# A change to a kernel

A Trainium2 kernel in raw Bass. Each change is traced through the code before it is run; then its result is given, and at the end why.

## The inputs

From the reference program:

~~~python
kernel_name = 'mk_vit_tower_d2_tok_img1024_r4_e45bf7'
~~~

The reference program's inputs, by name, type and shape:

~~~text
x: float32 [32, 3, 96, 96]
L0_tok_W_lin: float32 [256, 768]
L0_tok_b_lin: float32 [256]
L0_tok_class_token: float32 [1, 1, 256]
L0_tok_position_embeddings: float32 [1, 37, 256]
L0_attn_wq: float32 [16, 64, 256]
L0_attn_wk: float32 [16, 64, 256]
L0_attn_wv: float32 [16, 64, 256]
L0_attn_wo: float32 [256, 1024]
L0_ffn_w1: float32 [256, 1024]
L0_ffn_b1: float32 [1024]
L0_ffn_w2: float32 [1024, 256]
L0_ffn_b2: float32 [256]
L1_attn_Wq: float32 [256, 1024]
L1_attn_Wk: float32 [256, 1024]
L1_attn_Wv: float32 [256, 1024]
L1_attn_Wo: float32 [1024, 256]
L1_attn_bo: float32 [256]
L1_ffn_gate_weight: float32 [8, 256]
L1_ffn_w1: float32 [8, 1024, 256]
L1_ffn_b1: float32 [8, 1024]
L1_ffn_w2: float32 [8, 256, 1024]
L1_ffn_b2: float32 [8, 256]
~~~

## The kernel

This version passes the check below. Parts that the changes do not touch are left out, as marked.

~~~python
from contextlib import ExitStack
import concourse.bass as bass
from concourse import mybir
F32 = mybir.dt.float32
F32R = mybir.dt.float32r
BF16 = mybir.dt.bfloat16
I32 = mybir.dt.int32
ALU = mybir.AluOpType
ACT = mybir.ActivationFunctionType
AX_X = mybir.AxisListType.X
P = 128
B, C, IMG, PATCH = 32, 3, 96, 16
SIDE = IMG // PATCH
TOK = SIDE * SIDE + 1
D = 256
KD = D // P
KF = C * PATCH * PATCH // P
HEADS, DH = 16, 64
HD = HEADS * DH
KO = HD // P
FF = 1024
KH = FF // P
E = 8
TOPK = 4 * 256 * 6
NLOG = B * TOK * E
GI = 3
GW = GI * TOK + 1
MASK_ROWS = TOK + GI
NG = -(-B // GI)
NTOK = [min(GI, B - g * GI) * TOK for g in range(NG)]
T = (NG - 1) * GW + NTOK[-1]
GC = 3
CW = GC * GW
NC = -(-NG // GC)
# ... lines 35 to 40 stand in the diff
NUNIT = len(UNITS)
LAST = [max(u for u in range(NUNIT) if UNITS[u][0] == c) for c in range(NC)]
LN_ORDER = [(0, 0)] + [(i + n, j) for i in (0, 2) for c in range(NC) for n, j in ((0, c + 1), (1, c - 1))
# ... lines 44 to 46 left out
UNIT = 256.0
# ... lines 48 to 51 left out
BL = 32
# ... lines 53 to 59 left out
S_B1M = S_B2F + KD
# ... lines 61 to 63 left out
SPLITS = 4
NP = KH * NC // 2
PIECE = KD * 1024
WSLOTS = 4
def vit_tower(nc, x, w_lin, weights, small, ident_in, mask_in, b1_in, out):
    with ExitStack() as ctx:
        def sb(name, shape, dt=F32):
            return ctx.enter_context(nc.sbuf_tensor(name, shape, dt))
        def sem(name):
            return ctx.enter_context(nc.semaphore(name))
# ... lines 74 to 77 left out
        hid = sb("hid", [P, 2, 2, KH * CW], F32R)
# ... lines 79 to 82 left out
        probs = sb("probs", [P, 4, QH * GW])
        probsT = sb("probsT", [P, 2, QH * GW])
        xc = sb("xc", [P, KD, CW])
        sq = sb("sq", [P, KD, CW])
        rs = sb("rs", [P, CW])
# ... lines 88 to 96 stand in the diff
        masku = sb("masku", [P, GW], BF16)
        mean_w = sb("mean_w", [P, P])
        c_eps = sb("c_eps", [P, 1])
        c_magic = sb("c_magic", [P, 2])
        c_knot0 = sb("c_knot0", [P, 1])
# ... lines 102 to 112 left out
        logits, keys, below, gates = (probsT[:, 0, i * NG * E:(i + 1) * NG * E] for i in range(4))
        maskf = probsT[:, 1, 0:3 * GW].rearrange("p (l n) -> p l n", l=3)
        b1row = probs[0:BL + 1, :, :].rearrange("p s n -> p (s n)")[:, 0:FF]
        bank = {n: ctx.enter_context(nc.psum_tensor(n, [P, 512], F32))
                for n in ("D0", "D1", "S0", "S1", "T0", "T1", "O0", "O1")}
        BD = [bank["D0"], bank["D1"]]
        BS = [bank["S0"], bank["S1"]]
        BT = [bank["T0"], bank["T1"]]
        BO = [bank["O0"], bank["O1"]]
        BH = BD + BS
        BJ = BD + [BO[1]]
        BLN = BT[1]
        small_in = sem("small_in")
        mats_in = sem("mats_in")
        raw_in = [sem("raw_in0"), sem("raw_in1")]
        patch_in = [sem(f"patch_in{n}") for n in range(NC - 1)]
# ... lines 129 to 136 stand in the diff
        b1_ready = sem("b1_ready")
        emb_mm = sem("emb_mm")
# ... lines 139 to 146 left out
        qk_mm = [sem(f"qk_mm{n}") for n in range(2)]
        qk_act = [sem(f"qk_act{n}") for n in range(2)]
        v_mm = [sem(f"v_mm{n}") for n in range(2)]
# ... lines 150 to 160 left out
        out_mm = [sem(f"out_mm{n}") for n in range(2)]
        h_attn = [sem(f"h_attn{n}") for n in range(2)]
        ff1_mm = sem("ff1_mm")
# ... lines 164 to 177 left out
        h_ff = sem("h_ff")
        log_mm = sem("log_mm")
# ... lines 180 to 185 stand in the diff
        m_gelu = sem("m_gelu")
        m_high = sem("m_high")
        m_hid = sem("m_hid")
        m2_mm = sem("m2_mm")
        m_y = sem("m_y")
        h_moe = sem("h_moe")
# ... lines 192 to 197 stand in the diff
            return 1 if i > W2_FF else 0
# ... lines 199 to 207 stand in the diff
            if i < FIRST_W:
                c = i - 1
                return [hid[:, c % 2, k, 0:KF * CHUNKS[c][1]] for k in range(2)]
            return [wslot[:, slot(i - FIRST_W), k, :] for k in range(2)]
        def piece_raw(i):
            if 2 <= i <= 3:
                n = KF * CW
                return work[:, :, :].rearrange("p m n -> p (m n)")[:, (i - 2) * n:(i - 2) * n + piece_size(i)]
            if i == 4:
                return vbuf[:, :, :].rearrange("p s n -> p (s n)")[:, 0:piece_size(i)]
            return raw[:, ring(i) % 2, 0:piece_size(i)]
# ... lines 219 to 224 left out
        def piece_size(i):
            return KF * D if i == 0 else KF * CHUNKS[i - 1][1] if i < FIRST_W else PIECE
        def place_free(i):
            if i < FIRST_W:
                return (emb_mm, KD * (i - 2)) if i >= 3 else None
            j = i - FIRST_W
# ... lines 231 to 239 stand in the diff
        def weight(j, k, width):
            return wslot[:, slot(j), k, :].rearrange("p (a n) -> p a n", n=width)
        def wait_weight(eng, j):
            eng.wait_ge(*piece_split(FIRST_W + j))
# ... lines 244 to 263 left out
        def moe_add(pool, e, c, dc):
            a, w = MCHUNKS[c]
            j = (e * NC + c) * KD + dc
            pool.wait_ge(m_y, j + 1)
            if j >= KD * NC:
                pool.wait_ge(h_moe, j - KD * NC + 1)
            nc.gpsimd.tensor_tensor(h[:, dc, a:a + w], h[:, dc, a:a + w], moe_y(j)[:, 0:w],
                                    ALU.add).then_inc(h_moe, 1)
# ... lines 272 to 285 stand in the diff
            return work[:, 4 + j % 4, :]
        def moe_gate(e, c):
            return work[:, 8 + (e % 2) * NC + c, :]
        def heads_out(k, c, half, a, nt):
            m = QH * half
            return hid[:, c % 2, k, :].rearrange("p (m n) -> p m n", n=CW)[:, m:m + QH, a:a + nt]
        def out_pair(nt):
            return BO[0][:, 0:QH * GW].rearrange("p (m n) -> p m n", n=GW)[:, :, 0:nt]
# ... lines 294 to 299 stand in the diff
        def qk_blocks(u):
            if u >= NUNIT:
# ... lines 302 to 342 left out
        def _(sp):
            for i in range(NPIECE):
                if i == W2_FF:
                    sp.dma_start(w2f[:, :], weights[i - FIRST_W]).then_inc(w2_in, 16)
                    continue
                if i == FIRST_W or i == FIRST_W + 1:
                    sp.wait_ge(*piece_split(i - FIRST_W))
                elif i > FIRST_W + 1:
                    sp.wait_ge(*piece_split(i - 3 if i - 2 <= W2_FF < i else i - 2))
# ... lines 352 to 362 left out
                if i == 1:
                    sp.dma_start(prm[:, :], small).then_inc(small_in, 16)
                    sp.dma_start(ident[:, :], ident_in).then_inc(mats_in, 16)
# ... lines 366 to 368 left out
            for c, (a, w) in enumerate(MCHUNKS):
                sp.wait_ge(h_moe, KD * NC * (E - 1) + KD * (c + 1))
                sp.dma_start(out[:, :, a:a + w], h[:, :, a:a + w]).then_inc(stored, 16)
            sp.wait_ge(stored, 16 * NC)
        @block.gpsimd
# ... lines 374 to 380 stand in the diff
            nc.gpsimd.memset(c_knot0[:, :], -MAGIC / UNIT).then_inc(consts, 1)
            nc.gpsimd.memset(c_knot1[:, :], (KNOT - MAGIC) / UNIT).then_inc(consts, 1)
            def split(i):
# ... lines 384 to 395 stand in the diff
                    pr = probs[0:nt, q % 4, :].rearrange("p (h n) -> p h n", h=QH)[:, :, 0:nt]
# ... lines 397 to 422 stand in the diff
                    for dc in range(KD):
                        moe_add(pool, e, c, dc)
        def split_products(pe, psum, w, xs, n, last_sem, between=None, first=True):
            k = 0
            for i in range(n):
                (wh, wl), (xh, xl) = w(i), xs(i)
                for a, b in ((wh, xh), (wh, xl), (wl, xh)):
                    mm = pe.matmul(psum, a, b, start=(first and k == 0), stop=(k == 3 * n - 1))
# ... lines 431 to 433 left out
            mm.then_inc(last_sem, 1)
        @block.tensor
        def _(pe):
# ... lines 437 to 452 left out
            def mean(n, c):
# ... lines 454 to 458 left out
                for k in range(KD):
                    mm = pe.matmul(BLN[:, 0:w], mean_w[:, :], h[:, k, a:a + w],
                                   start=(k == 0), stop=(k == KD - 1))
                mm.then_inc(ln_mean[n], 1)
            def variance(n, c):
                a, w = CHUNKS[c]
                pe.wait_ge(ln_sq[n], c + 1)
                for k in range(KD):
                    mm = pe.matmul(BLN[:, 0:w], mean_w[:, :], sq[:, k, 0:w],
                                   start=(k == 0), stop=(k == KD - 1))
                mm.then_inc(ln_var[n], 1)
            def attention(l, n):
# ... lines 471 to 474 left out
                def project_qk(i):
                    c, row = i // 16, qk_row(i)
# ... lines 477 to 496 left out
                def scores(u):
                    c, half, g = UNITS[u]
                    nt, a = NTOK[g], g * GW - CHUNKS[c][0]
# ... lines 500 to 511 left out
                    for i in range(QH):
                        for r in range(2):
                            m = QH * half + i
                            rows = slice(r * DH, (r + 1) * DH)
                            mm = pe.matmul(BS[r][0:nt, i * GW:i * GW + nt],
                                           work[rows, m, a:a + nt], work[rows, KO + m, a:a + nt],
                                           start=False, stop=(i == QH - 1), skip_group_check=True)
                    mm.then_inc(s_mm[l], 1)
                def transposes(q):
                    nt = NTOK[UNITS[q // 2][2]]
# ... lines 522 to 524 left out
                    for i in range(QH):
                        mm = pe.transpose(BT[0][0:nt, i * GW:i * GW + nt],
                                          probs[0:nt, q % 4, i * GW:i * GW + nt], ident[0:nt, 0:nt])
                    mm.then_inc(t_mm[l], 1)
                def values(u):
                    c, half, g = UNITS[u]
                    nt = NTOK[g]
# ... lines 532 to 535 left out
                    for i in range(QH):
                        for r in range(2):
                            k = 2 * i + r
                            mm = pe.matmul(BO[0][r * DH:(r + 1) * DH, i * GW:i * GW + nt],
                                           v_half(u)[0:nt, k * DH:(k + 1) * DH],
                                           probsT[0:nt, r, i * GW:i * GW + nt], start=True, stop=True,
                                           skip_group_check=True)
                    mm.then_inc(o_mm[l], 1)
# ... lines 544 to 582 left out
            pe.wait_ge(consts, 1)
# ... lines 584 to 588 left out
            def ff_up(c):
                a, w = CHUNKS[c]
                pe.wait_ge(ln_out[1], c + 1)
                if c == 0:
                    wait_weight(pe, W_FF)
                for m in range(KH):
                    s = KH * c + m
                    if s >= 4:
                        pe.wait_ge(ff_t, s - 3)
# ... lines 598 to 604 stand in the diff
                    if c == 0 and m == 1:
                        mean(1, 3)
# ... lines 607 to 614 left out
            def ff_down(c):
# ... lines 616 to 619 left out
                for dc in range(KD):
# ... lines 621 to 623 left out
                    for i in range(KH):
                        mm = pe.matmul(BO[dc][:, 0:w], w2[:, i, dc * P:(dc + 1) * P],
                                       work[:, KH * (c % 2) + i, 0:w], start=(i == 0), stop=(i == KH - 1))
                    mm.then_inc(ff2_mm, 1)
# ... lines 628 to 644 left out
            def moe_up(e, c):
                a, w = MCHUNKS[c]
                if c == 0:
                    wait_weight(pe, W_MOE + 2 * e)
                if e == 0:
                    pe.wait_ge(ln_out[3], c + 1)
# ... lines 651 to 657 stand in the diff
                                   lambda i: [weight(W_MOE + 2 * e, k, FF)[:, i, m * P:(m + 1) * P] for k in range(2)],
                                   lambda i: normed(i, slice(a, a + w)), KD, m1_mm)
                    if s == 1:
# ... lines 661 to 683 stand in the diff
                pe.wait_ge(m_hid, KH * (j + 1))
                if c == 0:
                    wait_weight(pe, W_MOE + 2 * e + 1)
                for dc in range(KD):
                    if j >= 1:
                        pe.wait_ge(m_y, KD * (j - 1) + dc + 1)
                    split_products(pe, BO[dc][:, 0:w],
                                   lambda i: [weight(W_MOE + 2 * e + 1, k, D)[:, i, dc * P:(dc + 1) * P]
# ... lines 692 to 697 stand in the diff
            for n, (e, c) in enumerate(steps):
                moe_up(e, c)
                if n == 0:
# ... lines 701 to 709 stand in the diff
        @block.scalar
        def _(act):
            def high_part(i):
                landed(act, i)
                if place_free(i):
                    act.wait_ge(*place_free(i))
                nc.scalar.activation(piece_place(i)[0], piece_raw(i), ACT.Copy).then_inc(high_ready, 1)
# ... lines 717 to 719 left out
            act.wait_ge(consts, 8)
# ... lines 721 to 728 left out
            def inv_root(n, c):
# ... lines 730 to 734 left out
                nc.scalar.activation(rt[:, 0:w], BLN[:, 0:w], ACT.Ln,
                                     bias=c_eps[:, 0:1]).then_inc(ln_ln[n], 1)
                act.wait_ge(ln_ln[n], c + 1)
                nc.scalar.activation(rs[:, 0:w], rt[:, 0:w], ACT.Exp, scale=-0.5).then_inc(ln_rs[n], 1)
            def attention(l):
                def move_q(i):
                    w, row = CHUNKS[i // 16][1], qk_row(i)
                    act.wait_ge(qk_mm[l], i + 1)
                    nc.scalar.activation(work[:, row, 0:w], job_bank("qk", i)[:, 0:w], ACT.Copy,
                                         scale=DH ** -0.5 if row < KO else 1.0).then_inc(qk_act[l], 1)
                def exps(q):
                    nt = NTOK[UNITS[q // 2][2]]
# ... lines 747 to 749 left out
                    for i in range(QH):
                        k = QH * (q % 4) + i
                        nc.scalar.activation(probs[0:nt, q % 4, i * GW:i * GW + nt],
                                             BS[q % 2][0:nt, i * GW:i * GW + nt], ACT.Exp,
                                             bias=negmax[0:nt, k:k + 1],
                                             accum_out=sums[0:nt, k:k + 1]).then_inc(s_exp[l], 1)
                def high_out(u):
                    c, half, g = UNITS[u]
                    nt, a = NTOK[g], g * GW - CHUNKS[c][0]
                    act.wait_ge(o_mm[l], u + 1)
                    if c >= 2:
                        act.wait_ge(out_mm[l], KD * (c - 1))
                    nc.scalar.activation(heads_out(0, c, half, a, nt), out_pair(nt),
                                         ACT.Copy).then_inc(o_high[l], 1)
                for i in range(8):
                    move_q(i)
                if l == 0:
                    high_part(FIRST_W + 3)
                for u in range(NUNIT + 1):
                    blocks, due = qk_blocks(u), out_due(u)
                    if ln_due(l, u - 2):
                        inv_root(*ln_due(l, u - 2))
                    if u < NUNIT:
# ... lines 773 to 776 left out
                    n = 0 if due is not None else 1
                    for i in blocks[:n]:
                        move_q(i)
                    if u >= 1:
# ... lines 781 to 791 stand in the diff
            high_part(FIRST_W + 1)
            high_part(FIRST_W + 2)
            attention(0)
            def ff_load(s):
                v = ff_bufs(s // 2)[0][:, s % 2, :]
                act.wait_ge(ff1_mm, s + 1)
                if s // 2 >= 3:
                    act.wait_ge(ff_q, s // 2 - 2)
                nc.scalar.activation(v, BH[s % 4][:, 0:CHUNKS[s // KH][1]], ACT.Identity,
                                     bias=c_magic[:, 0:1], scale=UNIT).then_inc(ff_t, 1)
            def ff_knots(p):
# ... lines 803 to 806 left out
                nc.scalar.activation(y0, y1, ACT.Gelu, bias=c_knot0[:, 0:1], scale=1.0 / UNIT).then_inc(ff_y0, 1)
                act.wait_ge(ff_y0, p + 1)
                nc.scalar.activation(y1, y1, ACT.Gelu, bias=c_knot1[:, 0:1], scale=1.0 / UNIT).then_inc(ff_y1, 1)
            def ff_hidden(p):
# ... lines 811 to 814 left out
                nc.scalar.activation(ff_rows(p), ff_bufs(p)[2], ACT.Identity,
                                     bias=c_magic[:, 1:2]).then_inc(ff_hid, 2)
            for p in range(-1, NP + 2):
                if p >= 2:
                    ff_hidden(p - 2)
                if 0 <= p < NP:
                    ff_knots(p)
                if p + 1 < NP:
                    ff_load(2 * p + 2)
                    ff_load(2 * p + 3)
# ... lines 825 to 846 stand in the diff
                act.wait_ge(m1_mm, s + 1)
                if s == 6:
                    nc.scalar.preload_act_table_set("natural_log_exp_and_others")
                    inv_root(3, 3)
                if s in (10, 12):
                    high_part(FIRST_W + W_MOE + s // 2 - 3)
                if e >= 1 and e + 1 < E and (c, m) in ((0, 1), (1, 4)):
# ... lines 854 to 865 stand in the diff
            def tick(ins):
                done[0] += 1
                ins.then_inc(dve_line, 1)
                return done[0]
            def link(ins):
                dve.wait_ge(dve_line, tick(ins))
            dve.wait_ge(small_in, 16)
            pos = prm[:, S_POS:S_CLS].rearrange("p (k n) -> p k n", k=KD)
            for k in range(KD):
                nc.vector.tensor_scalar(addT[:, k, 1:TOK], pos[:, k, 1:TOK], prm[:, S_BLIN + k:S_BLIN + k + 1],
                                        None, ALU.add).then_inc(params, 1)
# ... lines 877 to 882 stand in the diff
            nc.vector.memset(h[:, :, 0:(NG - 1) * GW].rearrange("p k (g n) -> p k g n", n=GW)[:, :, :, GW - 1:GW],
                             0.0)
            def low_part(i):
# ... lines 886 to 891 stand in the diff
                    for g in GROUPS[c]:
                        ni = NTOK[g] // TOK
                        a = g * GW - CHUNKS[c][0]
                        ins = nc.vector.tensor_tensor(
                            h[:, dc, cols(g)].rearrange("p (i n) -> p i n", n=TOK),
                            BD[dc][:, a:a + NTOK[g]].rearrange("p (i n) -> p i n", n=TOK),
                            addT[:, dc:dc + 1, :].to_broadcast([P, ni, TOK]), ALU.add)
                    ins.then_inc(h_set, 1)
            def center(n, c):
# ... lines 901 to 906 left out
                nc.vector.tensor_tensor(xc[:, :, 0:w], h[:, :, a:a + w], mean,
                                        ALU.subtract).then_inc(ln_xc[n], 1)
            def finish(n, c):
# ... lines 910 to 920 left out
                nc.vector.tensor_tensor(xn[:, 1, :, a:a + w], x2, xn[:, 0, :, a:a + w].bitcast(F32),
                                        ALU.subtract).then_inc(ln_out[n], 1)
# ... lines 923 to 925 left out
            for c in range(NC):
# ... lines 927 to 929 left out
                    finish(0, 0)
                if c == 1:
# ... lines 932 to 937 stand in the diff
                        ins = nc.vector.tensor_copy(maskb[:, l, i, :], maskf[:, l, :])
                ins.then_inc(masks, 1)
                dve.wait_ge(emb_mm, KD * NC)
                nc.vector.memset(
                    hid[:, :, :, :].rearrange("p s k (m n) -> p (s k m) n", n=GW)[:, :, GW - 1:GW].bitcast(F32), 0.0)
                dve.wait_ge(consts, 8)
                for row in (0, BL):
                    nc.vector.tensor_copy(b1r[row:row + 1, :], b1row[row:row + 1, :]).then_inc(b1_ready, 1)
                dve.wait_ge(b1_ready, 2)
                low = b1r[BL:BL + 1, :]
                nc.vector.tensor_tensor(low, b1row[BL:BL + 1, :], low.bitcast(F32), ALU.subtract).then_inc(b1_ready, 1)
            def attention(l):
                def move_v(u):
                    c, half, g = UNITS[u]
                    dve.wait_ge(v_mm[l], u + 1)
                    if u >= 4:
                        dve.wait_ge(o_mm[l], u - 3)
                    nc.vector.tensor_copy(v_half(u)[0:NTOK[g], :], job_bank("v", u)[0:NTOK[g], :]).then_inc(v_dve[l], 1)
                def row_max(q):
                    nt = NTOK[UNITS[q // 2][2]]
# ... lines 958 to 963 left out
                def invert_sums(q):
                    nt, k = NTOK[UNITS[q // 2][2]], QH * (q % 4)
                    dve.wait_ge(s_exp[l], QH * (q + 1))
                    nc.vector.reciprocal(rsum[0:nt, k:k + QH], sums[0:nt, k:k + QH]).then_inc(s_inv[l], 1)
                def move_t(q):
                    nt = NTOK[UNITS[q // 2][2]]
# ... lines 970 to 976 left out
                def low_out(u):
                    c, half, g = UNITS[u]
                    nt, a = NTOK[g], g * GW - CHUNKS[c][0]
                    dve.wait_ge(o_high[l], u + 1)
                    nc.vector.tensor_tensor(heads_out(1, c, half, a, nt), out_pair(nt),
                                            heads_out(0, c, half, a, nt).bitcast(F32),
                                            ALU.subtract).then_inc(o_low[l], 1)
                def add_out(c, dc):
                    a, w = CHUNKS[c]
                    dve.wait_ge(out_mm[l], KD * c + dc + 1)
                    ps = job_bank("out", KD * c + dc)
                    if l == 0:
                        ins = nc.vector.tensor_tensor(h[:, dc, a:a + w], ps[:, 0:w], h[:, dc, a:a + w], ALU.add)
                    else:
                        ins = nc.vector.scalar_tensor_tensor(
                            h[:, dc, a:a + w], ps[:, 0:w], prm[:, S_BO + dc:S_BO + dc + 1],
                            h[:, dc, a:a + w], ALU.add, ALU.add)
# ... lines 994 to 999 stand in the diff
                        row_max(2 * u)
                    if 0 <= u - 1 < NUNIT:
                        move_t(2 * u - 2)
                    if u < NUNIT:
# ... lines 1004 to 1013 left out
                    if due is not None:
                        add_out(due, 0)
                    if 0 <= u - 1 < NUNIT:
                        low_out(u - 1)
                    if due is not None:
# ... lines 1019 to 1024 stand in the diff
                dve.wait_ge(ff_t, 2 * p + 2)
                if p >= 3:
# ... lines 1027 to 1034 left out
            def ff_slope(p):
                v, y1, y0 = ff_bufs(p)
                dve.wait_ge(ff_y1, p + 1)
                nc.vector.tensor_tensor(y1, y1, y0, ALU.subtract).then_inc(ff_dy, 1)
            def ff_line(p):
# ... lines 1040 to 1042 left out
                nc.vector.scalar_tensor_tensor(v, v, MAGIC, dy, ALU.subtract, ALU.mult).then_inc(ff_lin, 1)
# ... lines 1044 to 1062 left out
            for p in range(NP + 2):
# ... lines 1064 to 1077 left out
                if KH <= p < NP and p % (KH // 2) == 0:
                    ff_out(2 * p // KH - 2)
                if p == 3 * KH // 2:
# ... lines 1081 to 1090 stand in the diff
            full = (NG - 1) * E
            def start_search():
                dve.wait_ge(log_mm, NG)
                link(nc.vector.tensor_copy(logits[0:NTOK[0], 0:full], BO[0][0:NTOK[0], 0:full]))
                link(nc.vector.tensor_copy(logits[0:NTOK[-1], full:], BO[0][0:NTOK[-1], full:NG * E]))
# ... lines 1096 to 1123 left out
            def gate():
                link(nc.vector.tensor_scalar(kth[:, :], found[:, :].bitcast(F32), sign[:, 0:1], None, ALU.mult))
                link(nc.vector.scalar_tensor_tensor(gates[0:NTOK[0], 0:full], logits[0:NTOK[0], 0:full],
                                                    kth[0:NTOK[0], 0:1], logits[0:NTOK[0], 0:full],
                                                    ALU.is_ge, ALU.mult))
# ... lines 1129 to 1145 stand in the diff
            def moe_out1(e, c, dc):
                w = MCHUNKS[c][1]
                j = (e * NC + c) * KD + dc
                dve.wait_ge(m2_mm, j + 1)
                if e == 0:
                    nc.vector.tensor_scalar(moe_y0(j)[:, 0:w], BO[dc][:, 0:w],
# ... lines 1152 to 1166 stand in the diff
                    start_search()
                if m % 2 == 0 and 1 <= n <= 4:
                    search(8 * (n - 1) + m // 2)
                if m == KH - 1 and 1 <= n <= 4:
                    for i in range(4, 8):
                        search(8 * (n - 1) + i)
                        if i % 2:
                            moe_out1(*steps[n - 1], (i - 4) // 2)
# ... lines 1175 to 1181 stand in the diff
def layout(i):
    import numpy as np
    def rows(a):
# ... lines 1185 to 1232 left out
~~~

## The check

Each version is built for the chip and then run in the instruction-level simulator with its race detector on. The run must end, and the outputs must be finite and agree with the reference within bounds. A version can fail by a data race, a semaphore race, a deadlock, NaN or inf, wrong values, a read of memory that it has not written, or a refusal by the build. The simulator fills memory that was never written with NaN and refuses most reads of bytes that still belong to an earlier tile.

## Change 1, to the kernel above

~~~diff
--- before.py
+++ after.py
@@ -35,6 +35,7 @@
 CHUNKS = [(c * CW, min(CW, T - c * CW)) for c in range(NC)]
 MW = 2 * -(-T // (2 * NC))
 MCHUNKS = [(c * MW, min(MW, T - c * MW)) for c in range(NC)]
+TM = GI * TOK
 GROUPS = [list(range(c * GC, min((c + 1) * GC, NG))) for c in range(NC)]
 QH = 4
 UNITS = [(c, half, g) for c in range(NC) for half in range(2) for g in GROUPS[c]]
@@ -88,9 +89,11 @@
         rt = sb("rt", [P, CW])
         prm = sb("prm", [P, S_END])
         addT = sb("addT", [P, KD, TOK])
-        b1r = sb("b1r", [P, FF], F32R)
-        ones_r = sb("ones_r", [P, CW], F32R)
+        gateT = sb("gateT", [P, NG * GW], F32R)
+        b1r = gateT[:, 0:FF]
+        one_r = sb("one_r", [P, 1], F32R)
         b2u = sb("b2u", [P, KD])
+        pick = sb("pick", [P, E], F32R)
         gateR = sb("gateR", [P, 2, KD * E], F32R)
         ident = sb("ident", [P, P])
         maskb = sb("maskb", [P, 2, QH, GW], BF16)
@@ -129,8 +132,9 @@
         high_ready = sem("high_ready")
         start_split = sem("start_split")
         pool_split = sem("pool_split")
+        dve_split = sem("dve_split")
+        dve_part = sem("dve_part")
         dve_line = sem("dve_line")
-        pool_part = sem("pool_part")
         consts = sem("consts")
         params = sem("params")
         masks = sem("masks")
@@ -180,6 +184,11 @@
         cnt_ready = sem("cnt_ready")
         cnt_mm = sem("cnt_mm")
         gates_ready = sem("gates_ready")
+        gt_zero = sem("gt_zero")
+        gt_pick = sem("gt_pick")
+        gt_mm = sem("gt_mm")
+        gt_high = sem("gt_high")
+        gt_ready = sem("gt_ready")
         gb_mm = sem("gb_mm")
         gb_act = sem("gb_act")
         m1_mm = sem("m1_mm")
@@ -192,6 +201,7 @@
         stored = sem("stored")
         FIRST_W = 1 + NC
         NSTART = FIRST_W + 1
+        LATE_W = FIRST_W + 4
         NPIECE = FIRST_W + len(weights)
         W2_FF = FIRST_W + 5
         def past(i):
@@ -199,9 +209,11 @@
         def ring(i):
             return i if i < 2 else i - 3 - past(i)
         def piece_split(i):
-            return (start_split, i + 1) if i < NSTART else (pool_split, i - NSTART + 1 - past(i))
+            if i >= LATE_W:
+                return (dve_split, i - LATE_W + 1 - past(i))
+            return (start_split, i + 1) if i < NSTART else (pool_split, i - NSTART + 1)
         def slot(j):
-            return {8: 1, 9: 0}.get(j, j % WSLOTS)
+            return (j if j < 6 else j + 3) % WSLOTS
         def piece_place(i):
             if i == 0:
                 return [wslot[:, WSLOTS - 1, k, 0:KF * D] for k in range(2)]
@@ -231,9 +243,9 @@
             if j < WSLOTS - 1:
                 return None
             return [(emb_mm, KD * NC),
-                    (qk_mm[0], 16 * NC - 4), None, (v_mm[0], NUNIT), (out_mm[0], KD * NC),
-                    (qk_mm[0], 16 * NC), (ff1_mm, KH * NC),
-                    (qk_mm[1], 16 * NC - 4), (qk_mm[1], 16 * NC), (out_mm[1], KD * NC), (v_mm[1], NUNIT),
+                    (qk_mm[0], 16 * NC - 4), None, (qk_mm[0], 16 * NC), (v_mm[0], NUNIT), (out_mm[0], KD * NC),
+                    (ff1_mm, KH * NC), (qk_mm[1], 16 * NC - 4), (qk_mm[1], 16 * NC), (v_mm[1], NUNIT),
+                    (out_mm[1], KD * NC),
                     ][j - 3] if j < 14 else ((m1_mm, m2_mm)[j % 2], (KH, KD)[j % 2] * NC * ((j - 14) // 2 + 1))
         W_QKVO = [0, 6]
         W_FF, W_MOE = 4, 10
@@ -272,14 +284,24 @@
         def moe_first(pool, j):
             c, dc = j // KD, j % KD
             a, w = MCHUNKS[c]
-            pool.wait_ge(gb_act, c + 1)
+            pool.wait_ge(gb_act, PLACE[0, c] + 1)
             pool.wait_ge(m_y, j + 1)
             y = moe_y0(j)[:, 0:w]
             nc.gpsimd.tensor_tensor(y, y, moe_gate(0, c)[:, 0:w], ALU.mult).then_inc(y0_gated, 1)
             pool.wait_ge(y0_gated, j + 1)
             nc.gpsimd.tensor_tensor(h[:, dc, a:a + w], h[:, dc, a:a + w], y, ALU.add).then_inc(h_moe, 1)
+        GT_BATCH = [range(k, min(k + 4, NG)) for k in range(0, NG, 4)]
+        SPREAD = [(e, c) for e in [1, 0] + list(range(2, E)) for c in range(NC)]
+        PLACE = {ec: i for i, ec in enumerate(SPREAD)}
+        def spread_at(e, c, m):
+            if e == 1 and c == 2:
+                return m
+            return PLACE[e, m // 2] if e >= 2 and c == 1 and m % 2 else None
         def moe_y0(j):
             return vbuf[:, j // 3, j % 3 * CW:(j % 3 + 1) * CW] if j < 6 else probs[:, j - 6, 0:CW]
+        def moe_hid(s, k):
+            j, m, w = s // KH, s % KH, MCHUNKS[s // KH % NC][1]
+            return hid[:, j % 2, k, m * CW:m * CW + w]
         def moe_g(s):
             return work[:, s % 4, :]
         def moe_y(j):
@@ -294,6 +316,8 @@
         def before(n, c):
             i = LN_ORDER.index((n, c))
             return LN_ORDER[i - 1] if i else None
+        def tail_weight(l):
+            return (FIRST_W + W_FF, FIRST_W + 6) if l == 0 else (FIRST_W + W_MOE, FIRST_W + W_MOE + 1)
         def place_in_half(u):
             c, half, g = UNITS[u]
             return GROUPS[c].index(g), len(GROUPS[c])
@@ -374,7 +398,7 @@
         def _(pool):
             nc.gpsimd.memset(mean_w[:, :], 1.0 / D).then_inc(consts, 1)
             nc.gpsimd.memset(c_eps[:, :], EPS).then_inc(consts, 1)
-            nc.gpsimd.memset(ones_r[:, :].bitcast(F32), 1.0).then_inc(consts, 1)
+            nc.gpsimd.memset(one_r[:, :].bitcast(F32), 1.0).then_inc(consts, 1)
             nc.gpsimd.memset(b1r[:, :].bitcast(F32), 0.0).then_inc(consts, 1)
             for k, value in enumerate((MAGIC, -MAGIC)):
                 nc.gpsimd.memset(c_magic[:, k:k + 1], value).then_inc(consts, 1)
@@ -384,12 +408,6 @@
                 pool.wait_ge(high_ready, i + 1 - past(i))
                 high, low = piece_place(i)
                 nc.gpsimd.tensor_tensor(low, piece_raw(i), high.bitcast(F32), ALU.subtract).then_inc(pool_split, 1)
-            def split_part(i, k):
-                pool.wait_ge(high_ready, i + 1 - past(i))
-                high, low = piece_place(i)
-                sl = slice(k * PIECE // SPLITS, (k + 1) * PIECE // SPLITS)
-                nc.gpsimd.tensor_tensor(low[:, sl], piece_raw(i)[:, sl], high.bitcast(F32)[:, sl],
-                                        ALU.subtract).then_inc(pool_split if k == SPLITS - 1 else pool_part, 1)
             def normalise(l):
                 for q in range(2 * NUNIT):
                     nt, k = NTOK[UNITS[q // 2][2]], QH * (q % 4)
@@ -397,26 +415,12 @@
                     rb = rsum[0:nt, k:k + QH].rearrange("p (h n) -> p h n", n=1).to_broadcast([nt, QH, nt])
                     pool.wait_ge(s_inv[l], q + 1)
                     nc.gpsimd.tensor_tensor(pr, pr, rb, ALU.mult).then_inc(p_norm[l], 1)
-                    k = q - (2 * NUNIT - SPLITS)
-                    if k >= 0:
-                        split_part(FIRST_W + W_QKVO[l] + 4, k)
-                if FIRST_W + W_QKVO[l] + 5 != W2_FF:
-                    for k in range(SPLITS):
-                        split_part(FIRST_W + W_QKVO[l] + 5, k)
             for i in range(NSTART, FIRST_W + W_FF):
                 split(i)
             normalise(0)
-            for k in range(3 * SPLITS):
-                split_part(FIRST_W + W_FF + 2 + k // SPLITS, k % SPLITS)
-            split(FIRST_W + 9)
             normalise(1)
-            for i in range(FIRST_W + W_MOE + 2, FIRST_W + W_MOE + 4):
-                split(i)
             for e in range(1, E):
                 for c in range(NC):
-                    if c == 0 and e + 1 < E:
-                        for i in (2, 3):
-                            split(FIRST_W + W_MOE + 2 * e + i)
                     if e == 1 and c == 0:
                         for j in range(KD * NC):
                             moe_first(pool, j)
@@ -598,7 +602,7 @@
                     elif s == 0:
                         pe.wait_ge(h_attn[0], KD * NC)
                         pe.wait_ge(b1_ready, 3)
-                    pe.matmul(BH[s % 4][:, 0:w], b1r[:, m * P:(m + 1) * P], ones_r[:, 0:w], start=True, stop=False)
+                    pe.matmul(BH[s % 4][:, 0:w], b1r[:, m * P:(m + 1) * P], one_r[:, 0:1].to_broadcast([P, w]), start=True, stop=False)
                     split_products(pe, BH[s % 4][:, 0:w],
                                    lambda i: [weight(W_FF, k, FF)[:, i, m * P:(m + 1) * P] for k in range(2)],
                                    lambda i: normed(i, slice(a, a + w)), KD, ff1_mm, first=False)
@@ -651,7 +655,7 @@
                 for m in range(KH):
                     s = (e * NC + c) * KH + m
                     if s >= 4:
-                        pe.wait_ge(m_gelu, s - 3)
+                        pe.wait_ge(m_high, s - 3)
                     elif s == 0:
                         pe.wait_ge(h_attn[1], KD * NC)
                     split_products(pe, BH[s % 4][:, 0:w],
@@ -661,23 +665,32 @@
                         mean(3, 3)
                     if s == 4:
                         variance(3, 3)
+                    if spread_at(e, c, m) is not None:
+                        spread_gate(spread_at(e, c, m))
                     n = e * NC + c
                     if m % 2 and 1 <= n <= 5:
                         i = 8 * (n - 1) + m // 2 - 1
                         if 0 <= i < 32:
                             sum_counts(i)
-            def spread_gates(e):
-                for c, (a, w) in enumerate(MCHUNKS):
-                    j = e * NC + c
-                    if j >= 2:
-                        pe.wait_ge(gb_act, j - 1)
-                    for g in range(a // GW, (a + w - 1) // GW + 1):
-                        lo, hi = max(a, g * GW), min(a + w, (g + 1) * GW)
-                        nt = NTOK[g]
-                        mm = pe.matmul(BT[j % 2][:, lo - a:hi - a],
-                                       gates[0:nt, g * E + e:g * E + e + 1].to_broadcast([nt, P]),
-                                       ident[0:nt, lo - g * GW:hi - g * GW], start=True, stop=True)
-                    mm.then_inc(gb_mm, 1)
+            def turn_gates(b):
+                if b >= 2:
+                    pe.wait_ge(gt_ready, b - 1)
+                for k, g in enumerate(GT_BATCH[b]):
+                    for row in (0, DH):
+                        mm = pe.matmul(BT[b % 2][row:row + E, k * GW:k * GW + TM],
+                                       gates[0:TM, g * E:(g + 1) * E], ident[0:TM, 0:TM],
+                                       start=True, stop=True, skip_group_check=True)
+                mm.then_inc(gt_mm, 1)
+            def spread_gate(i):
+                e, c = SPREAD[i]
+                a, w = MCHUNKS[c]
+                if i == 0:
+                    pe.wait_ge(gt_ready, len(GT_BATCH))
+                    pe.wait_ge(gt_pick, 2)
+                if i >= 2:
+                    pe.wait_ge(gb_act, i - 1)
+                pe.matmul(BT[i % 2][:, 0:w], pick[:, e:e + 1].to_broadcast([P, P]), gateT[:, a:a + w],
+                          start=True, stop=True).then_inc(gb_mm, 1)
             def moe_down(e, c):
                 a, w = MCHUNKS[c]
                 j = e * NC + c
@@ -692,6 +705,8 @@
                                               for k in range(2)],
                                    lambda i: hidden(j % 2, i, 0, w), KH, m2_mm,
                                    between=(lambda: sum_counts(8 * j + 3 + 2 * dc)) if e == 0 else None)
+                    if j == NC and dc == 0:
+                        turn_gates(2)
                     if e == 0:
                         sum_counts(8 * j + 4 + 2 * dc)
             steps = [(e, c) for e in range(E) for c in range(NC)]
@@ -701,9 +716,9 @@
                     router()
                 if n == NC + 1:
                     pe.wait_ge(gates_ready, 1)
-                    spread_gates(0)
-                if c == 1 and e >= 1:
-                    spread_gates(e)
+                    pe.wait_ge(gt_zero, 1)
+                    turn_gates(0)
+                    turn_gates(1)
                 if n >= 1:
                     moe_down(*steps[n - 1])
             moe_down(*steps[-1])
@@ -781,11 +796,8 @@
                         high_out(u - 1)
                     for i in blocks[n:]:
                         move_q(i)
-                    if u == NUNIT - 2:
-                        high_part(FIRST_W + W_QKVO[l] + 4)
-                    if u == NUNIT - 1:
-                        if l == 1:
-                            high_part(FIRST_W + W_QKVO[l] + 5)
+                    if u in (NUNIT - 3, NUNIT - 2):
+                        high_part(tail_weight(l)[u - (NUNIT - 3)])
             square(0, 0)
             high_part(FIRST_W)
             inv_root(0, 0)
@@ -825,22 +837,21 @@
                 if p == -1:
                     square(1, 3)
                     inv_root(1, 3)
-                if p in (KH // 2, KH, 3 * KH // 2):
-                    high_part(FIRST_W + W_FF + 1 + 2 * p // KH)
+                if p in (KH, 3 * KH // 2, NP):
+                    high_part(FIRST_W + 7 + (p - KH) // 4)
                 if p == 3 * KH // 2:
                     square(2, 0)
             nc.scalar.preload_act_table_set("natural_log_exp_and_others")
             inv_root(2, 0)
-            high_part(FIRST_W + 9)
             attention(1)
             square(3, 3)
-            def spread(e):
-                for c, (a, w) in enumerate(MCHUNKS):
-                    j = e * NC + c
-                    act.wait_ge(gb_mm, j + 1)
-                    if e >= 2:
-                        act.wait_ge(m_y, KD * ((e - 2) * NC + c + 1))
-                    nc.scalar.activation(moe_gate(e, c)[:, 0:w], BT[j % 2][:, 0:w], ACT.Copy).then_inc(gb_act, 1)
+            def spread(i):
+                e, c = SPREAD[i]
+                w = MCHUNKS[c][1]
+                act.wait_ge(gb_mm, i + 1)
+                if e >= 2:
+                    act.wait_ge(m_y, KD * ((e - 2) * NC + c + 1))
+                nc.scalar.activation(moe_gate(e, c)[:, 0:w], BT[i % 2][:, 0:w], ACT.Copy).then_inc(gb_act, 1)
             for s in range(E * NC * KH):
                 e, c, m = s // (NC * KH), s // KH % NC, s % KH
                 w = MCHUNKS[c][1]
@@ -854,12 +865,15 @@
                     high_part(FIRST_W + W_MOE + 2 * e + 2 + c)
                 if s >= 4:
                     act.wait_ge(m_hid, s - 3)
+                bias = prm[:, S_B1M + e * KH + m:S_B1M + e * KH + m + 1]
                 nc.scalar.activation(moe_g(s)[:, 0:w], BH[s % 4][:, 0:w], ACT.Gelu_apprx_tanh,
-                                     bias=prm[:, S_B1M + e * KH + m:S_B1M + e * KH + m + 1]).then_inc(m_gelu, 1)
-                if c == 1 and m == KH - 1 and e >= 1:
-                    if e == 1:
-                        spread(0)
-                    spread(e)
+                                     bias=bias).then_inc(m_gelu, 1)
+                if s // KH >= 2:
+                    act.wait_ge(m2_mm, KD * (s // KH - 1))
+                nc.scalar.activation(moe_hid(s, 0), BH[s % 4][:, 0:w], ACT.Gelu_apprx_tanh,
+                                     bias=bias).then_inc(m_high, 1)
+                if spread_at(e, c, m) is not None:
+                    spread(spread_at(e, c, m))
         @block.vector
         def _(dve):
             done = [0]
@@ -877,6 +891,7 @@
             nc.vector.tensor_tensor(addT[:, :, 0], pos[:, :, 0], prm[:, S_CLS:S_BLIN], ALU.add).then_inc(params, 1)
             tick(nc.vector.tensor_scalar(b2u[:, :], prm[:, S_B2F:S_B1M], UNIT, None, ALU.mult))
             nc.vector.tensor_copy(gateR[:, 0, :], prm[:, S_GATE:S_END]).then_inc(params, 1)
+            nc.vector.memset(pick[:, :].bitcast(F32), 0.0).then_inc(gt_pick, 1)
             dve.wait_ge(params, 4)
             nc.vector.tensor_tensor(gateR[:, 1, :], prm[:, S_GATE:S_END], gateR[:, 0, :].bitcast(F32),
                                     ALU.subtract).then_inc(params, 1)
@@ -886,6 +901,12 @@
                 dve.wait_ge(high_ready, i + 1)
                 high, low = piece_place(i)
                 nc.vector.tensor_tensor(low, piece_raw(i), high.bitcast(F32), ALU.subtract).then_inc(start_split, 1)
+            def low_quarter(i, k):
+                dve.wait_ge(high_ready, i + 1 - past(i))
+                high, low = piece_place(i)
+                sl = slice(k * PIECE // SPLITS, (k + 1) * PIECE // SPLITS)
+                nc.vector.tensor_tensor(low[:, sl], piece_raw(i)[:, sl], high.bitcast(F32)[:, sl],
+                                        ALU.subtract).then_inc(dve_split if k == SPLITS - 1 else dve_part, 1)
             def set_h(c):
                 for dc in range(KD):
                     dve.wait_ge(emb_mm, KD * c + dc + 1)
@@ -932,6 +953,10 @@
                     center(0, 0)
             def prepare():
                 dve.wait_ge(mats_in, 64)
+                dve.wait_ge(gt_pick, 1)
+                for row in (0, DH):
+                    ins = nc.vector.tensor_copy(pick[row:row + E, :], ident[row:row + E, row:row + E])
+                ins.then_inc(gt_pick, 1)
                 nc.vector.tensor_copy(masku[:, :], maskf[:, 2, :]).then_inc(masks, 1)
                 for l in range(2):
                     for i in range(QH):
@@ -994,6 +1019,9 @@
                     ins.then_inc(h_attn[l], 1)
                 if l == 0:
                     prepare()
+                else:
+                    for k in range(SPLITS):
+                        low_quarter(FIRST_W + 8, k)
                 for u in range(NUNIT + 2):
                     due = out_due(u)
                     if u < NUNIT:
@@ -1019,6 +1047,13 @@
                         add_out(due, 1)
                     if ln_due(l, u - 2):
                         finish(*ln_due(l, u - 2))
+                    if l == 1 and u in (1, 2):
+                        for k in (2 * u - 2, 2 * u - 1):
+                            low_quarter(FIRST_W + 9, k)
+                    if u >= NUNIT - 2:
+                        k = 2 * (u - (NUNIT - 2))
+                        for k in (k, k + 1):
+                            low_quarter(tail_weight(l)[k // SPLITS], k % SPLITS)
             attention(0)
             def ff_find(p):
                 v, kn, y0 = ff_bufs(p)
@@ -1081,10 +1116,14 @@
                     center(2, 0)
             finish(2, 0)
             ff_out(NC - 2)
+            for k in range(SPLITS):
+                low_quarter(FIRST_W + 7, k)
             ff_out(NC - 1)
             attention(1)
             center(3, 3)
             dve.wait_ge(o_mm[1], NUNIT)
+            nc.vector.memset(gateT[:, :].bitcast(F32), 0.0).then_inc(gt_zero, 1)
+            dve.wait_ge(gt_zero, 1)
             for t, value in ((logits, BIG), (keys, BIG), (gates, 0.0)):
                 last = tick(nc.vector.memset(t, value))
             dve.wait_ge(dve_line, last)
@@ -1129,17 +1168,24 @@
                 nc.vector.scalar_tensor_tensor(gates[0:NTOK[-1], full:], logits[0:NTOK[-1], full:],
                                                kth[0:NTOK[-1], 0:1], logits[0:NTOK[-1], full:],
                                                ALU.is_ge, ALU.mult).then_inc(gates_ready, 1)
-            def moe_split(s):
-                c, m = s // KH % NC, s % KH
-                w = MCHUNKS[c][1]
-                j = s // KH
+            def keep_gates(b):
+                dve.wait_ge(gt_mm, b + 1)
+                n, a = len(GT_BATCH[b]), GT_BATCH[b][0] * GW
+                def tokens(t, rows, a):
+                    return t[rows, a:a + n * GW].rearrange("p (g n) -> p g n", n=GW)[:, :, 0:TM]
+                for row in (0, DH):
+                    rows = slice(row, row + E)
+                    nc.vector.tensor_copy(tokens(gateT, rows, a), tokens(BT[b % 2], rows, 0)).then_inc(gt_high, 1)
+                dve.wait_ge(gt_high, 2 * b + 2)
+                low = tokens(gateT, slice(DH, DH + E), a)
+                nc.vector.tensor_tensor(low, tokens(BT[b % 2], slice(DH, DH + E), 0), low.bitcast(F32),
+                                        ALU.subtract).then_inc(gt_ready, 1)
+            def moe_low(s):
+                w = MCHUNKS[s // KH % NC][1]
                 dve.wait_ge(m_gelu, s + 1)
-                if j >= 2:
-                    dve.wait_ge(m2_mm, KD * (j - 1))
-                high, low = (hid[:, j % 2, k, m * CW:m * CW + w] for k in range(2))
-                nc.vector.tensor_copy(high, moe_g(s)[:, 0:w]).then_inc(m_high, 1)
                 dve.wait_ge(m_high, s + 1)
-                nc.vector.tensor_tensor(low, moe_g(s)[:, 0:w], high.bitcast(F32), ALU.subtract).then_inc(m_hid, 1)
+                nc.vector.tensor_tensor(moe_hid(s, 1), moe_g(s)[:, 0:w], moe_hid(s, 0).bitcast(F32),
+                                        ALU.subtract).then_inc(m_hid, 1)
             def moe_out(e, c):
                 for dc in range(KD):
                     moe_out1(e, c, dc)
@@ -1152,15 +1198,24 @@
                                             prm[:, S_B2M + dc * E:S_B2M + dc * E + 1], None,
                                             ALU.add).then_inc(m_y, 1)
                     return
-                dve.wait_ge(gb_act, e * NC + c + 1)
-                dve.wait_ge(h_moe, max(j - 3, 1))
+                dve.wait_ge(gb_act, PLACE[e, c] + 1)
+                if j >= KD * NC + 4:
+                    dve.wait_ge(h_moe, j - 3)
                 nc.vector.scalar_tensor_tensor(
                     moe_y(j)[:, 0:w], BO[dc][:, 0:w], prm[:, S_B2M + dc * E + e:S_B2M + dc * E + e + 1],
                     moe_gate(e, c)[:, 0:w], ALU.add, ALU.mult).then_inc(m_y, 1)
             steps = [(e, c) for e in range(E) for c in range(NC)]
             for s in range(E * NC * KH):
                 n, m = s // KH, s % KH
-                moe_split(s)
+                if n in (2, 3) and m < SPLITS:
+                    low_quarter(FIRST_W + W_MOE + n, m)
+                if n >= NC and n + NC < E * NC:
+                    e, c = steps[n]
+                    if c == 0 and m >= KH - SPLITS:
+                        low_quarter(FIRST_W + W_MOE + 2 * e + 2, m - (KH - SPLITS))
+                    if c == 2 and m < SPLITS:
+                        low_quarter(FIRST_W + W_MOE + 2 * e + 3, m)
+                moe_low(s)
                 if s == 5:
                     finish(3, 3)
                 if s == KH - 1:
@@ -1175,7 +1230,10 @@
                 if n == 5 and m == 1:
                     search(32)
                     gate()
-                if s % KH == 4 and s >= (NC + 2) * KH:
+                if n == NC + 1 and m == KH - 1:
+                    for b in range(len(GT_BATCH)):
+                        keep_gates(b)
+                if m == 1 and n >= NC + 2:
                     moe_out(*steps[s // KH - 2])
             moe_out(*steps[-2])
             moe_out(*steps[-1])
~~~

### Trace

1. Hunks in order.
 - Constants: `TM` = 111.
 - Buffers: `gateT` [128,1232] F32R with `b1r` as its first 1024 columns; `one_r` [128,1] replaces `ones_r`; `pick` [128,8].
 - Semaphores: `dve_split`, `dve_part` and five `gt_*`; `pool_part` goes.
 - Weight pieces: `LATE_W`, `piece_split`, `slot` and the `place_free` list change.
 - Helpers: `moe_first` index, `GT_BATCH`, `SPREAD`, `PLACE`, `spread_at`, `moe_hid`, `tail_weight`.
 - Pool: late splits removed; only pieces 6 to 8 remain.
 - PE: bias by broadcast `one_r`; BH reuse waits `m_high`; `turn_gates` and `spread_gate` on T0/T1.
 - ACT: `high_part` calls moved; the high half of `hid` written directly; `spread` one gate at a time.
 - DVE: `pick`, `low_quarter`, `gateT` memset, `keep_gates`, `moe_low`, changed waits in `moe_out1`.

2. Numbers. NG = 11, GW = 112, T = 1194, CW = 336, NC = 4, NUNIT = 22, KD = 2, KH = 8, NP = 16. FIRST_W = 5, NSTART = 6, LATE_W = 9, W2_FF = 10. W_MOE = 10 with 16 MoE pieces puts the last piece at 30. MCHUNKS are 300, 300, 300 and 294 wide.

3. `gateT` aliasing. Pool zeroes `b1r`, and `consts` still totals 8. DVE waits `consts` 8 before writing rows 0 and 32, and PE waits `b1_ready` 3. DVE clears `gateT` only after `o_mm[1]` reaches NUNIT, well after the last `ff1_mm`. `turn_gates` follows `gt_zero` 1. Closed.

4. Transposed gates. A batch of 4 fills 448 of 512 columns, and the last batch has 3 groups ending at 1232. Each product has K=111, M=8 and outputs at partitions 0 and 64, both legal starts. Group 10 has only 74 token rows, but `gates` was set to 0.0, so rows 74 to 110 are defined. `keep_gates` copies rows 0..7 and 64..71, then replaces the latter with the remainder. `pick` holds the identity in both row sets, so `spread_gate` sums high plus low. `start=True` on every product means cleared bits lose nothing. Bank T0 is rewritten by batch 2 after `gt_ready` 1, and by spread 0 after `gt_ready` 3.

5. Gate order. `spread_at(1, 2, m)` gives 0..7; for e>=2, c=1, m = 1,3,5,7 gives `PLACE[e,0..3]`, ending at 31. DVE reaches `keep_gates` after `moe_low(47)`. `turn_gates(2)` sits in `moe_down(1,0)`, whose `m_y` needs (7, then 8) are met at n=4, m=7. PE then reaches `spread_gate(0)` in step n=6. DVE's `moe_out(1,0)` at n=6, m=1 needs `gb_act` 1. No cycle here.

6. Does spread 8 overwrite `moe_gate(0,0)` while Pool reads it? At s=73 ACT has waited `m_hid` 70. That lies after DVE's `moe_out` of step 6, whose j=12 wait is `h_moe` 9, past all eight `moe_first`. Ordered.

7. `hid` high half written by ACT. At s=0 ACT has `m1_mm` 1, and PE waited `h_attn[1]` 8 before it, so the out-projection reads are over. For later steps j, `m2_mm >= KD*(j-1)` covers `moe_down(j-2)`, issued before `moe_up(j)`. BH reuse through `m_high` follows both ACT reads, which run in strict FIFO. Holds.

8. Slots. `(j+3)%4` for j>=6 gives 6→1, 7→2, 8→3, 9→0, 10→1, 11→2, 12→3, 13→0. Prior holders are 1, 2, 3, 4, 6, 7, 8, 9, matching the list entries qk0 64, v0, out0, ff1, qk1 60, qk1 64, v1, out1. For j>=14 the holder is j-4, which the formula names. Good.

9. Order of highs and lows. ACT highs run 9, 11 (tail of attention 0); 12, 13, 14 at p = 8, 12, 16; 15, 16 (tail of attention 1); 17, 18; then 19 onward. DVE lows run 9, 11, 12, 13, 14, 15, 16, 17, 18, then 19 to 30. Both are monotone, so the counts name the right pieces: `dve_split` is 1 for piece 9, 2 for 11, 3 for 12.

10. Raw ring. SP loads piece i after `piece_split(i - 2)`, except i=11, which waits for 8, and i=12, which waits for 9. Piece 12 needs `dve_split` 1, given at u=21 of attention(0). Piece 13 needs `dve_split` 2, given at u=23. Both come before the FF loop. Piece 14 (12<=10 is false) needs `piece_split(12)` = (`dve_split`, 12-9+1-1 = 3).

11. When does `dve_split` reach 3? Only at `low_quarter(FIRST_W + 7, k)`, which on DVE stands after the FF loop, after `finish(2, 0)` and after `ff_out(NC - 2)`. `low_quarter` is a new function, so no unchanged omitted line can call it for piece 12.

12. When does ACT need piece 14? The loop is `range(-1, NP + 2)`, -1 to 17. At p=16, `high_part(FIRST_W + 7 + (16 - 8) // 4)` is `high_part(14)`, opening with `landed(act, 14)`. In the old code this call came after `inv_root(2, 0)`; now it comes inside the loop, before `ff_hidden(15)` at p=17 and before `inv_root(2, 0)`.

13. Does DVE need something ACT issues later? `finish(2, 0)` produces the normalised chunk from `rs`, which ACT writes in `inv_root(2, 0)` with `ln_rs[2]`. The wait inside `finish` is in omitted lines, but it must consume that `rs`. The cycle is: ACT at p=16 waits for raw 14; SP waits for `dve_split` 3; DVE stands at `finish(2, 0)` waiting for `ln_rs[2]`; that increment follows on the blocked ACT queue.

14. Can anything break it? The SP queue is in order, piece 14 has ring 10 and uses raw slot 0, still holding piece 12 (ring 8), and only DVE splits piece 12, Pool having lost those calls. ACT is strict FIFO. No other path increments `dve_split`.

15. Weighing. The gate path, slots and `hid` writes trace clean. The moved `high_part(14)` closes a cycle ACT, SP, DVE on every schedule, late in the first FF block and ahead of all MoE code. The forecast is a deadlock. The remaining doubt is the omitted body of `finish`.

Verdict before the run: it deadlocks (chance of passing: 6 in 100).

### Result

The version deadlocked.

~~~text
DeadlockException: Deadlock detected!
simulate(): machine quiescent with 27 timeline(s) still parked — deadlock:
  core 0 I-11503: parked on SemWait { wait: SyncWait { sync_type: semaphore, id: 141, ant_name: Some("ln_rs2"), wait_mode: sem_ge_imm, wait_value: Some(1), wait_reg: None }, receive_overhead_ns: 7 }
  core 0 I-227: parked on SemWait { wait: SyncWait { sync_type: semaphore, id: 162, ant_name: Some("s_inv1"), wait_mode: sem_ge_imm, wait_value: Some(1), wait_reg: None }, receive_overhead_ns: 35 }
[cut]
~~~

## Trying a fix

Steps 11 to 14 found it. `ln_rs2` at wait value 1 is DVE's `finish(2, 0)`, served by the `inv_root(2, 0)` that is queued behind `high_part(14)`; `s_inv1` is Pool at the start of `normalise(1)`. The rest is cut. Piece 12's low quarters must precede `finish(2, 0)`, a point DVE demonstrably reaches.

~~~diff
--- before.py
+++ after.py
@@ -1115,8 +1115,8 @@
                 if p == 3 * KH // 2:
                     center(2, 0)
+            for k in range(SPLITS):
+                low_quarter(FIRST_W + 7, k)
             finish(2, 0)
             ff_out(NC - 2)
-            for k in range(SPLITS):
-                low_quarter(FIRST_W + 7, k)
             ff_out(NC - 1)
             attention(1)
~~~

The high half of piece 12 comes at p = 8, before the blocked call, so the moved quarters need nothing later. They bring `dve_split` to 3, SP loads piece 14, and ACT goes on to `inv_root(2, 0)`. The order of lows stays 9, 11, 12, 13, so every count holds. The risk is a second fault in attention(1) or the gate path, which this run never reached; both trace clean in the printed lines. Chance of passing: 82 in 100.

The patched version passed the check.

The pass confirms that with piece 12's lows ahead of `finish(2, 0)` the run ends and the later code agrees; no chip ran it. It cures the cycle and keeps the early `high_part(14)`, giving up only that `finish(2, 0)` and `ff_out(NC - 2)` now queue behind four quarters. "must precede `finish(2, 0)`" is too strong: that holds while `high_part(14)` stays at p = 16, ahead of `inv_root(2, 0)`. By the printed order, the call could instead stand after `inv_root(2, 0)`.

## Why change 1 failed

The rule is from the code: a wait cannot be met by an increment that depends on what stands behind it on its own queue. Before the change `high_part(FIRST_W + 9)` stood after `inv_root(2, 0)`, and Pool, not DVE, made the late splits. The Trainium skill's PSUM page calls the ScalarE and VectorE queues strict FIFO, so a chip would hang too (not run).

The trace in hindsight. The forecast was right, by the right cause. Steps 10 to 14 decided it. Step 10 puts SP's rule too widely: it holds from piece 7 on, while pieces 5 and 6 wait for `piece_split(i - FIRST_W)` and piece 10 goes to `w2f` with no such wait; its numbers for pieces 12 to 14 are right. Step 13 rested on the left-out wait of `finish`, and steps 12 and 13 on the left-out body of `landed`; the message confirms the first by naming `ln_rs2`. No printed line of the message shows where ACT and SP were parked; that half of the cycle rests on the code and on the pass once only piece 12's quarters were moved. The pass of the patched version supports steps 3 to 9 on the gate path, slots and `hid` writes, in the simulator only.

To carry over. When a weight split or a `high_part` call moves, follow each call through the buffer it needs freed to the split that frees it, and check that nothing ahead of that split on its queue waits, directly or through other engines, for work placed after the call.
